# Head scores of the in-loop scoring pipeline issued once per batch of units, with SBUF freed from constants and rings to hold the extra buffers

A Trainium2 kernel in raw Bass, reviewed for correctness before it was run.

## The reference

~~~python
import numpy as np
import jax
import jax.numpy as jnp
def _softmax(x, axis=-1):
    return jax.nn.softmax(x, axis=axis)
def _gelu(x):
    return jax.nn.gelu(x, approximate=True)
def _silu(x):
    return jax.nn.silu(x)
def _sigmoid(x):
    return jax.nn.sigmoid(x)
def _layernorm(x, axis=-1, eps=1e-05):
    m = jnp.mean(x, axis=axis, keepdims=True)
    v = jnp.var(x, axis=axis, keepdims=True)
    return (x - m) / jnp.sqrt(v + eps)
def _scatter_add(tgt, idx, src, axis=0):
    return tgt.at[idx].add(src)
def _segment_sum(src, seg, n):
    return jax.ops.segment_sum(src, seg, n)
kernel_name = 'mk_gnn_preln_d1_gnn_r8_da88e5'
def setup_inputs(seed: int=0):
    np.random.seed(seed)
    _w = jnp.asarray
    def _rec_inputs():
        import jax
        import jax.numpy as jnp
        _gk = jax.random.key(seed)
        x = -0.000202 + 1 * jax.random.normal(jax.random.fold_in(_gk, 1), (12500, 128), jnp.float32)
        _s = jax.random.randint(jax.random.fold_in(_gk, 2), (200000,), 0, 12500, jnp.int32)
        _d = jax.random.randint(jax.random.fold_in(_gk, 3), (200000,), 0, 12500, jnp.int32)
        _loop = jnp.arange(12500, dtype=jnp.int32)
        src = jnp.concatenate([_s, _d, _loop])
        dst = jnp.concatenate([_d, _s, _loop])
        _o = jnp.argsort(dst, stable=True)
        src = src[_o]
        dst = dst[_o]
        edge_attr_64 = -5.3897e-05 + 0.999841 * jax.random.normal(jax.random.fold_in(_gk, 11), (412500, 64), jnp.float32)
        return (x, src, dst, edge_attr_64)
    x, src, dst, edge_attr_64 = _rec_inputs()
    def _L0_gnn_setup():
        import jax, jax.numpy as jnp
        import numpy as np
        N, E, D, DE, H = (6250, 50000, 128, 64, 8)
        EPS = 1e-05
        SLOPE = 0.2
        key = jax.random.key(seed)
        ks = jax.random.split(key, 16)
        def lin(k, fan_in, fan_out):
            return (jax.random.normal(k, (fan_in, fan_out), jnp.float32) / np.sqrt(fan_in)).astype(jnp.float32)
        return {'node_features': jax.random.normal(ks[0], (N, D), jnp.float32), 'edge_features': jax.random.normal(ks[1], (E, DE), jnp.float32), 'Wn': lin(ks[2], D, D), 'bn': jnp.zeros((D,), jnp.float32), 'Wq': lin(ks[3], D, D), 'bq': jnp.zeros((D,), jnp.float32), 'Wk': lin(ks[4], D, D), 'bk': jnp.zeros((D,), jnp.float32), 'Wv': lin(ks[5], D, D), 'bv': jnp.zeros((D,), jnp.float32), 'We': lin(ks[6], DE, D), 'be': jnp.zeros((D,), jnp.float32), 'A1': lin(ks[7], 3 * D, D), 'b1': jnp.zeros((D,), jnp.float32), 'A2': lin(ks[8], D, H), 'b2': jnp.zeros((H,), jnp.float32), 'gamma': jnp.ones((D,), jnp.float32), 'beta': jnp.zeros((D,), jnp.float32), 'edge_index': jax.random.randint(ks[9], (2, E), 0, N, dtype=jnp.int32)}
    _L0_gnn_all = _L0_gnn_setup()
    _L0_gnn_in = {k: v for k, v in _L0_gnn_all.items() if k in ('Wn', 'bn', 'Wq', 'bq', 'Wk', 'bk', 'Wv', 'bv', 'We', 'be', 'A1', 'b1', 'A2', 'b2', 'gamma', 'beta')}
    del _L0_gnn_all
    return {'x': x, 'src': src, 'dst': dst, 'edge_attr_64': edge_attr_64, 'L0_gnn_Wn': _L0_gnn_in['Wn'], 'L0_gnn_bn': _L0_gnn_in['bn'], 'L0_gnn_Wq': _L0_gnn_in['Wq'], 'L0_gnn_bq': _L0_gnn_in['bq'], 'L0_gnn_Wk': _L0_gnn_in['Wk'], 'L0_gnn_bk': _L0_gnn_in['bk'], 'L0_gnn_Wv': _L0_gnn_in['Wv'], 'L0_gnn_bv': _L0_gnn_in['bv'], 'L0_gnn_We': _L0_gnn_in['We'], 'L0_gnn_be': _L0_gnn_in['be'], 'L0_gnn_A1': _L0_gnn_in['A1'], 'L0_gnn_b1': _L0_gnn_in['b1'], 'L0_gnn_A2': _L0_gnn_in['A2'], 'L0_gnn_b2': _L0_gnn_in['b2'], 'L0_gnn_gamma': _L0_gnn_in['gamma'], 'L0_gnn_beta': _L0_gnn_in['beta']}
def reference(x, src, dst, edge_attr_64, L0_gnn_Wn, L0_gnn_bn, L0_gnn_Wq, L0_gnn_bq, L0_gnn_Wk, L0_gnn_bk, L0_gnn_Wv, L0_gnn_bv, L0_gnn_We, L0_gnn_be, L0_gnn_A1, L0_gnn_b1, L0_gnn_A2, L0_gnn_b2, L0_gnn_gamma, L0_gnn_beta):
    import jax
    import jax.numpy as jnp
    def _L0_gnn_ref(node_features, edge_features, Wn, bn, Wq, bq, Wk, bk, Wv, bv, We, be, A1, b1, A2, b2, gamma, beta, edge_index):
        import jax, jax.numpy as jnp
        import numpy as np
        N, E, D, DE, H = (6250, 50000, 128, 64, 8)
        EPS = 1e-05
        SLOPE = 0.2
        num_nodes = node_features.shape[0]
        h = node_features @ Wn + bn
        q = node_features @ Wq + bq
        k = node_features @ Wk + bk
        v = node_features @ Wv + bv
        eh = edge_features @ We + be
        src, tgt = (edge_index[0], edge_index[1])
        attn_in = jnp.concatenate([q[src], k[tgt], eh], axis=-1)
        hmid = jax.nn.leaky_relu(attn_in @ A1 + b1, SLOPE)
        scores = jax.nn.leaky_relu(hmid @ A2 + b2, SLOPE)
        w = jax.nn.softmax(scores.mean(axis=-1), axis=0)
        out = jax.ops.segment_sum(w[:, None] * v[tgt], src, num_segments=num_nodes)
        y = h + out
        mu = y.mean(axis=-1, keepdims=True)
        var = y.var(axis=-1, keepdims=True)
        return gamma * (y - mu) / jnp.sqrt(var + EPS) + beta
    edge_index = jnp.stack([src, dst])
    h = jnp.maximum(_layernorm(x, axis=-1), 0.0)
    x = x + _L0_gnn_ref(h, edge_attr_64, L0_gnn_Wn, L0_gnn_bn, L0_gnn_Wq, L0_gnn_bq, L0_gnn_Wk, L0_gnn_bk, L0_gnn_Wv, L0_gnn_bv, L0_gnn_We, L0_gnn_be, L0_gnn_A1, L0_gnn_b1, L0_gnn_A2, L0_gnn_b2, L0_gnn_gamma, L0_gnn_beta, edge_index)
    return x
_drawn_inputs = setup_inputs
def setup_inputs(seed=0):
    import zlib
    import numpy as np
    out = dict(_drawn_inputs(seed))
    spreads = {'L0_gnn_bn': (0.0, 0.1),
     'L0_gnn_bq': (0.0, 0.8),
     'L0_gnn_bk': (0.0, 0.8),
     'L0_gnn_bv': (0.0, 2.0),
     'L0_gnn_be': (0.0, 0.8),
     'L0_gnn_b1': (0.0, 0.8),
     'L0_gnn_b2': (0.0, 0.8),
     'L0_gnn_gamma': (1.0, 0.2),
     'L0_gnn_beta': (0.0, 0.1)}
    factors = {'edge_attr_64': 48.162,
     'L0_gnn_Wq': 54.797,
     'L0_gnn_Wk': 8.0,
     'L0_gnn_Wv': 64.0,
     'L0_gnn_We': 55.587,
     'L0_gnn_A1': 55.174,
     'L0_gnn_A2': 55.423}
    for name, (base, spread) in spreads.items():
        noise = np.random.default_rng([zlib.crc32(name.encode()), seed]).standard_normal(out[name].shape)
        drawn = base * np.exp(spread * noise) if base else spread * noise
        out[name] = jnp.asarray(drawn.astype(out[name].dtype))
    for name, factor in factors.items():
        out[name] = (out[name] * factor).astype(out[name].dtype)
    return out
~~~

## The kernel before

This version passed the check below.

Parts that the change does not touch are left out, as marked.

~~~python
from collections import namedtuple
from contextlib import ExitStack
import concourse.bass as bass
from concourse import mybir
P = 128
PER = 8
GE = P * PER
UNROLL = 4
COPIES = 4
HALF = PER // 2
WIN = 64
EPS = 1e-5
SLOPE = 0.2
UNIT = 4
CAPS = (16 * P, 20 * P)
FILLED = (13, 16)
TAILS = (3, 4)
CUT = 178
FIRST_PASSES = CAPS[0] // (UNIT * P)
PASSES = FIRST_PASSES + CAPS[1] // (UNIT * P)
MASKED = FIRST_PASSES - 1
DONE = 7
EARLY = 68
START = 76
PREP = 12
AHEAD = 8
QUICK = 368
BODY = 8
LEFT_BODY = 12
LEFT_RING = 6
BUNCH = 3
SOON = 8
PAIR = 2 * PASSES
RING = 8
BITS = 3
BATCH = 4
COLS = 32
SEG = 64
FIRST = 12
WHOLE = 12582912.0
ALU = mybir.AluOpType
ACT = mybir.ActivationFunctionType
# ... lines 43 to 45 left out
AX_X = mybir.AxisListType.X
AX_XY = mybir.AxisListType.XY
RMAX = bass.bass_isa.ReduceOp.max
RADD = bass.bass_isa.ReduceOp.add
# ... lines 50 to 69 left out
def gnn_layer(nc, x, src, dst, edge, Wn, bn, Wq, bq, Wk, bk, Wv, bv, We, be, A1, b1, A2, b2,
              gamma, beta, out):
    N, D = x.shape
    E, DE = edge.shape
    H = A2.shape[1]
    assert D == P and DE == P // 2 and WIN + DE == P
    FULL = E // GE
    LAST = FULL
    NG = FULL + 1
    TAIL0 = E - GE
    AGAIN = FULL * GE - TAIL0
    NT = -(-N // P)
    WIDE = N - (P - 1) * NT
    NPAD = NT * P
    NBK = NT + 1
    ROWS = tuple(NT * n + GE for n in CAPS)
    RW = 264
    U0 = D + 1
    ZROWS = -(-(N + P) // P) * P
    CH = -(-NG // P)
    NU = NT * PASSES
    SPLIT = 7 * (P // 8)
    assert MASKED * UNIT + UNIT == CAPS[0] // P and PASSES == DONE + 2
    assert E % GE and 0 < WIDE < NT and NT % 2 == 0 and WIDE % 2 == 0
    q_tab = nc.dram_tensor("q_tab", [NPAD, D], F32).ap()
    kv_tab = nc.dram_tensor("kv_tab", [NPAD, 2 * D], F32).ap()
    qb_tab = nc.dram_tensor("qb_tab", [NPAD, BITS * D], BF16).ap()
    slots_tab = [nc.dram_tensor(f"slots{h}", [ROWS[h], RW], F32).ap() for h in range(2)]
    acc = [nc.dram_tensor(f"acc{r}", [ZROWS, D], F32).ap() for r in range(COPIES)]
# ... lines 99 to 106 left out
        return h, b * CAPS[h] + (p - h * FIRST_PASSES) * (UNIT * P)
    with ExitStack() as ctx:
        def sb(name, shape, dt=F32):
            return ctx.enter_context(nc.sbuf_tensor(name, shape, dt))
        def sem(name):
            return ctx.enter_context(nc.semaphore(name))
        passed = sem("passed")
        eps = sb("eps", [P, 1])
        ident = sb("ident", [P, P])
        ident_b = sb("ident_b", [P, P], BF16)
        before_b = sb("before_b", [P, P], BF16)
        lower = sb("lower", [P, PER, PER])
        ones_b = sb("ones_b", [P, P], BF16)
        iota_f = sb("iota_f", [P, P])
        start_f = sb("start_f", [P, 2, NBK])
        slot_of = sb("slot_of", [P, 2 * UNIT])
        part = sb("part", [P, 3])
        dump = sb("dump", [P, PER])
        no_row = sb("no_row", [P, max(TAILS), RW])
        tail_mask = sb("tail_mask", [P, PER])
        h_sb = sb("h_sb", [P, NT, D])
        w2 = sb("w2", [P, D])
        win = sb("win", [P, UNROLL, 2 * D])
        a2 = sb("a2", [P, H])
        b2_rep = sb("b2_rep", [P, PER, H])
        a2_at = sb("a2_at", [P, BATCH, COLS])
        b2_at = sb("b2_at", [P, 1])
        same_edge = sb("same_edge", [P, BATCH * UNIT])
        gamma_b = sb("gamma_b", [P, D])
        beta_b = sb("beta_b", [P, D])
        base_neg = sb("base_neg", [P, CH * P])
        base_i = sb("base_i", [P, CH * P], I32)
        local_i = sb("local_i", [P, 1], I32)
        ok_i = sb("ok_i", [P, 1], I32)
        cnt = sb("cnt", [P, 2, NBK])
        score = sb("score", [P, NU * UNIT])
        NB = 4
        NSTEP = NT // NB
        assert NT % NB == 2
        with ExitStack() as st:
            def tmp(name, shape, dt=F32):
                return st.enter_context(nc.sbuf_tensor(name, shape, dt))
            def psum(name, shape):
                return st.enter_context(nc.psum_tensor(name, shape, F32))
# ... lines 151 to 209 left out
            N_FILLED = 14
            N_MADE = N_FILLED + 13
            N_READY = 12
            ON_DVE = NB - 1
            LOADS = 16
            FIRST_LOADS = 7
            LOOP_END = 16
# ... lines 217 to 223 left out
            with nc.Block() as block:
                @block.gpsimd
                def _(pool):
# ... lines 227 to 232 left out
                    nc.gpsimd.memset(dump[:], 0.0).then_inc(made, 1)
                    nc.gpsimd.memset(ones_b[:], 1.0).then_inc(made, 1)
                    nc.gpsimd.memset(win[:], 0.0).then_inc(made, 1)
                    nc.gpsimd.memset(ok_i[:], 0).then_inc(made, 1)
                    nc.gpsimd.memset(no_row[:], 0.0).then_inc(made, 1)
                    nc.gpsimd.memset(a2_at[:], 0.0).then_inc(made, 1)
                    nc.gpsimd.memset(b2_at[:], 0.0).then_inc(made, 1)
# ... lines 240 to 252 left out
                    nc.gpsimd.affine_select(out=edge_of, in_=edge_of, compare_op=ALU.is_ge, fill=0.0,
                                            base=0, pattern=[[-H, BATCH], [-COLS, UNIT]], channel_multiplier=1).then_inc(made, 1)
                    pool.wait_ge(made, N_FILLED + 6)
                    nc.gpsimd.affine_select(out=edge_of, in_=edge_of, compare_op=ALU.is_ge, fill=0.0,
                                            base=H - 1, pattern=[[H, BATCH], [COLS, UNIT]], channel_multiplier=-1).then_inc(made, 1)
                    nc.gpsimd.iota(part_i[:, 0:1], [[0, 1]], base=0, channel_multiplier=1).then_inc(made, 1)
                    nc.gpsimd.iota(part_i[:, 1:2], [[0, 1]], base=N, channel_multiplier=1).then_inc(made, 1)
                    nc.gpsimd.iota(iota_i[:], [[1, P]], base=0, channel_multiplier=0).then_inc(made, 1)
                    for h in range(2):
                        nc.gpsimd.iota(start_i[:, h, :], [[CAPS[h], NBK]], base=0, channel_multiplier=0).then_inc(made, 1)
                    nc.gpsimd.iota(slot_of_i[:], [[P, 2 * UNIT]], base=MASKED * UNIT * P, channel_multiplier=1).then_inc(made, 1)
                    pool.wait_ge(made, N_MADE)
# ... lines 265 to 281 left out
                def _(sp):
# ... lines 283 to 333 left out
                    node_steps(sp, step)
                    sp.wait_ge(b2_in, 16 * UNIT * BATCH)
                    sp.wait_ge(stored[0], 32 * (NSTEP // 2) + 32)
                    sp.wait_ge(stored[1], 32 * (NSTEP // 2))
# ... lines 338 to 423 left out
                def _(dve):
# ... lines 425 to 512 left out
                    nc.vector.tensor_copy(base_i[:], ps_w[:, 0, 0:CH * P]).then_inc(span_chain, 1)
                    nc.vector.tensor_reduce(span[:], ps_w[:, 1, 0:CH * P], AX_X, ALU.max).then_inc(span_chain, 1)
                    dve.wait_ge(span_chain, 5)
                    nc.vector.tensor_scalar(local_i[:], span[:], float(WIN - 1), None, ALU.is_le).then_inc(span_chain, 1)
# ... lines 517 to 528 left out
        LOOPS_END = UNROLL * (LAST // UNROLL)
# ... lines 530 to 533 left out
        INSIDE = DONE * NT
        def has_unit(o, i, k):
            return (not known(i)) or 0 <= i * o.units + k < o.u_total
        def past_unit(o, i, k):
            return (not known(i)) or i * o.units + k >= 0
        def unit_of(o, i, k):
            return i + k // o.units, k % o.units
        def bodies(o):
            return -(-o.u_total // o.units)
        def units_left(o, i):
            return o.units if not known(i) else min(o.units, o.u_total - i * o.units)
        def batch_size(o, i, k):
            return min(BATCH, units_left(o, i) - k // BATCH * BATCH)
        def ended(o, i, k):
            if not past_unit(o, i, k):
                return None
            i, k = unit_of(o, i, k)
            return (i, k) if k % BATCH == batch_size(o, i, k) - 1 else None
        def in_count(o, i, k):
            n = o.u_rows.shape[1]
            return i * (32 * (o.units // n)) + 32 * (k // n + 1)
        def spread_count(o, i, k):
            g = i * o.units + k
            if o.inside:
                return g + 1
            return 1 if known(i) and g < 3 else g
        def heads_count(o, i, k):
            if o.inside:
                return i * o.units + k + 3
            i, k = unit_of(o, i, k)
            return i * o.units + k // BATCH * BATCH + (batch_size(o, i, k) + 4)
        def z_count(o, i, k):
            return i * o.units + k + 2
        def batch_at(o, i, k):
            i, k = unit_of(o, i, k)
            return i * (o.units // BATCH) + k // BATCH
        def sum_count(o, i, k):
            i, k = unit_of(o, i, k)
            return i * o.units + k // BATCH * BATCH + (batch_size(o, i, k) + (3 if o.inside else 7))
        def load_unit(sp, o, r, b, p, freed):
            if freed is not None:
                sp.wait_ge(o.z_ready, freed)
                sp.sem_inc(passed, 1)
            h, row = place_of(p, b)
            sp.dma_start(o.u_rows[:, r, :, :],
                         slots_tab[h][bass.ds(row, UNIT * P), :].rearrange("(c p) f -> p c f", p=P)[:, :, D:D + U0]).then_inc(o.u_in[r], 16)
            sp.dma_start(o.q_bits[:, r, :], qb_tab[bass.ds(b * P, P), :]).then_inc(o.u_in[r], 16)
        def spread_lo(pe, o, i, k):
            g, n, r = i * o.units + k, o.ps_lo.shape[1], o.lo_b.shape[1]
            pe.wait_ge(o.lo_ready, g + 1)
            if past_unit(o, i, k - n):
                pe.wait_ge(o.one_ready, g - (n - 1))
            for c in range(UNIT):
                last = pe.matmul(o.ps_lo[:, k % n, c, :], o.lo_b[:, k % r, c:c + 1].to_broadcast([P, P]), ident_b[:],
                                 is_transpose=o.inside, start=True, stop=True)
            return last
        def make_z(pe, o, i, k):
            g, n = i * o.units + k, o.ps_z.shape[1]
            r, one = o.u_rows.shape[1], o.onehot.shape[1]
            pe.wait_ge(o.u_in[k % r], in_count(o, i, k))
            if past_unit(o, i, k - n):
                pe.wait_ge(o.mid_ready, g - (n - 1))
            for c in range(UNIT):
                pe.matmul(o.ps_z[:, k % n, c, :], o.u_rows[:, k % r, c, 1:U0], ident[:], is_transpose=True,
                          start=(c == 0), stop=False, skip_group_check=True)
            pe.wait_ge(o.one_ready, g + 1)
            for m in range(BITS):
                last = pe.matmul(o.ps_z[:, k % n, :, :].rearrange("p c e -> p (c e)"), o.q_bits[:, k % r, m * D:(m + 1) * D],
                                 o.onehot[:, k % one, :, :].rearrange("p c e -> p (c e)"), start=False,
                                 stop=(m == BITS - 1), skip_group_check=True)
            return last
        def heads(pe, o, i, k):
            g, n, m = i * o.units + k, o.mid.shape[1], k % BATCH
            pe.wait_ge(o.mid_ready, g + 1)
            if m == 0 and past_unit(o, i, k - 1):
                pe.wait_ge(o.raised_ready, batch_at(o, i, k))
            if k == 1 and o.ps_sum is o.ps_s and past_unit(o, i, -o.units):
                pe.wait_ge(o.scored, i)
            for c in range(UNIT):
                last = pe.matmul(o.ps_s[c * COLS:(c + 1) * COLS, 0:P], a2_at[:, m, :], o.mid[:, k % n, c, :],
                                 start=(m == 0), stop=(m == batch_size(o, i, k) - 1), skip_group_check=True)
            return last
        def sum_heads(pe, o, i, k):
            first = k // BATCH * BATCH
            at, w = first * UNIT, batch_size(o, i, k) * UNIT
            own = o.ps_sum is not o.ps_s
            pe.wait_ge(o.kept_ready, batch_at(o, i, k) + 1)
            if own and first == 0 and past_unit(o, i, -o.units):
                pe.wait_ge(o.scored, i)
            last = pe.matmul(o.ps_sum[:, P + at:P + at + w], o.kept[:], same_edge[:, 0:w], start=own, stop=True, skip_group_check=True)
            return last
        def raise_heads(act, o, i, k):
            first = k // BATCH * BATCH
            act.wait_ge(o.s_ready, heads_count(o, i, k))
            if past_unit(o, i, first - 1):
                act.wait_ge(o.kept_ready, batch_at(o, i, k))
            nc.scalar.activation(o.raised[:], o.ps_s[:, 0:P], ACT.Identity, bias=b2_at[:, 0:1]).then_inc(o.raised_ready, 1)
        def keep_heads(dve, o, i, k):
            first = k // BATCH * BATCH
            dve.wait_ge(o.raised_ready, batch_at(o, i, k) + 1)
            if past_unit(o, i, first - 1):
                dve.wait_ge(o.sum_made, sum_count(o, i, first - 1))
            nc.vector.scalar_tensor_tensor(o.kept[:], o.raised[:], SLOPE, o.raised[:], ALU.mult, ALU.max).then_inc(o.kept_ready, 1)
        def take_scores(dve, o, i):
            w = units_left(o, i) * UNIT
            at = bass.ds(i * (o.units * UNIT) + o.first * UNIT, w)
            dve.wait_ge(o.sum_made, sum_count(o, i, units_left(o, i) - 1))
            if o.inside:
                nc.vector.tensor_copy(score[:, at], o.ps_sum[:, P:P + w]).then_inc(o.scored, 1)
            else:
                dve.wait_ge(mask_chain, 2)
                nc.vector.tensor_tensor(score[:, at], o.ps_sum[:, P:P + w], weight[:, at], ALU.add).then_inc(o.scored, 1)
        def scale_z(act, o, i, k):
            g, n = i * o.units + k, o.low.shape[1]
# ... lines 648 to 652 left out
        def local_ids(dve, o, i, k):
            r, n = o.u_rows.shape[1], o.lo_b.shape[1]
            dve.wait_ge(o.u_in[k % r], in_count(o, i, k))
            if past_unit(o, i, k - n):
                dve.wait_ge(o.lo_spread, spread_count(o, i, k - n))
            nc.vector.tensor_copy(o.lo_b[:, k % n, :], o.u_rows[:, k % r, :, 0]).then_inc(o.lo_ready, 1)
        def one_of(dve, o, i, k):
            n = o.onehot.shape[1]
            dve.wait_ge(o.lo_spread, spread_count(o, i, k))
            if o.inside and past_unit(o, i, k - 2) and ended(o, i, k - 2):
                dve.wait_ge(o.raised_ready, batch_at(o, *ended(o, i, k - 2)) + 1)
            if past_unit(o, i, k - n):
                dve.wait_ge(o.z_ready, z_count(o, i, k - n))
# ... lines 666 to 674 left out
        with ExitStack() as st:
            def tmp(name, shape, dt=F32):
                return st.enter_context(nc.sbuf_tensor(name, shape, dt))
            def psum(name, shape):
                return st.enter_context(nc.psum_tensor(name, shape, F32))
# ... lines 680 to 686 left out
            mixed = tmp("mixed", [P, 2, PER, P])
            hot = tmp("hot", [P, 2, PER, NBK], BF16)
            twos = tmp("twos", [P, 2, HALF, NBK], BF16)
            held = tmp("held", [P, PER, NBK + PER])
            alike = tmp("alike", [P, PER, PER])
            base = tmp("base", [P, NBK])
            slot_f = tmp("slot_f", [P, UNROLL, PER])
            slot_i = tmp("slot_i", [P, UNROLL, PER], I32)
            rows = tmp("rows", [P, UNROLL, PER, RW])
            limit = tmp("limit", [P, PER])
            least = tmp("least", [P, 6])
            ps_e = psum("ps_e", [P, 2, HALF, P])
            ps_row = psum("ps_row", [P, 2, 2, 2 * D])
            ps_rank = psum("ps_rank", [P, 512])
            ps_dve = psum("ps_dve", [P, 512])
            ps_ls = psum("ps_ls", [P, 512])
            ps_s0 = ps_ls[:, 2 * P:]
            unit_made = sem("unit_made")
            o = Scores(inside=True, units=BODY, first=0, u_total=INSIDE,
                       u_rows=tmp("u_rows0", [P, RING, UNIT, U0]), q_bits=tmp("q_bits0", [P, RING, BITS * D], BF16),
                       lo_b=tmp("lo_b0", [P, 4, UNIT], BF16), onehot=tmp("onehot0", [P, 4, UNIT, P], BF16),
                       low=tmp("low0", [P, 1, UNIT, P]), mid=tmp("mid0", [P, 1, UNIT, P]),
                       raised=tmp("raised0", [P, P]), kept=tmp("kept0", [P, P]),
                       ps_lo=ps_ls[:, 0:2 * P].bitcast(BF16).rearrange("p (a c e) -> p a c e", a=1, c=UNIT),
                       ps_z=psum("ps_z0", [P, 1, UNIT, P]), ps_s=ps_s0, ps_sum=ps_s0,
                       u_in=[sem(f"u_in0_{r}") for r in range(RING)],
                       lo_ready=sem("lo_ready0"), lo_spread=unit_made, one_ready=sem("one_ready0"), z_ready=unit_made,
                       low_ready=sem("low_ready0"), mid_ready=sem("mid_ready0"), s_ready=unit_made,
                       raised_ready=sem("raised_ready0"), kept_ready=sem("kept_ready0"), sum_made=unit_made, scored=sem("scored0"))
            iota_p = ps_dve[:, 0:NBK]
            full_p = ps_dve[:, NBK:2 * NBK]
            index_in = sem("index_in")
            emptied = [sem("emptied0"), sem("emptied1")]
            early_seen = sem("early_seen")
            edges_in = [sem(f"edges_in{u}") for u in range(UNROLL)]
# ... lines 722 to 751 left out
            NSEG = len(bounds) - 1
            NQ = NT // 2
            STEADY = (QUICK - START) // UNROLL
            LAST_BODY = bodies(o) - 1
            END = units_left(o, LAST_BODY) - 1
            HELD_UP = [START + UNROLL * ((NT // 2 * p - AHEAD) // UNROLL) for p in range(DONE)]
            CHECKED = [p for p in range(DONE) if p != MASKED]
            AT_CUT = (CUT - 1 - START) // UNROLL
            EIGHT = 2 * UNROLL
            FAST = (LOOPS_END - QUICK) // EIGHT
# ... lines 762 to 783 left out
            def quick(eng, step):
                with eng.Fori(0, FAST) as i:
                    for j in range(EIGHT):
                        units = [unit_of(o, i * 3 + STEADY, 3 * j + n) for n in range(3)]
                        step(i * EIGHT + (QUICK + j), j % UNROLL, units)
            def one_body(i, step):
                for j in range(UNROLL):
                    step(i * UNROLL + START + j, j, [(i, 2 * j), (i, 2 * j + 1)])
            def last_body(step):
                for j in range(3):
                    step(LOOPS_END + j, j, [(LAST_BODY, 2 * j), (LAST_BODY, 2 * j + 1)])
            def both_steps(eng, step):
                one_body(0, step)
# ... lines 797 to 799 left out
            with nc.Block() as block:
                @block.sync
                def _(sp):
                    def load_indices(c):
                        g0, g1 = bounds[c], min(bounds[c + 1], FULL)
                        if c:
                            sp.wait_ge(index_in, 32 * c)
                        if c >= 2:
                            sp.wait_ge(index_chain, 4 * (c - 1))
                        for there, here in ((src, src_c), (dst, dst_c)):
                            sp.dma_start(here[:, c % 2, 0:g1 - g0, :], there[g0 * GE:g1 * GE].rearrange("(g p j) -> p g j", p=P, j=PER)
                                         ).then_inc(index_in, 16)
                            if c == NSEG - 1:
                                sp.dma_start(here[:, c % 2, g1 - g0:g1 - g0 + 1, :],
                                             there[TAIL0:E].rearrange("(g p j) -> p g j", p=P, j=PER)).then_inc(index_in, 16)
                    def empty(b, h):
                        sp.dma_start(slots_tab[h][bass.ds(b * CAPS[h] + FILLED[h] * P, TAILS[h] * P), :].rearrange("(p c) f -> p c f", p=P),
                                     no_row[:, 0:TAILS[h], :]).then_inc(emptied[h], 16)
                    def load_edges(s, u):
                        e0 = group_edges(s)
                        if at_least(s, UNROLL):
                            wait_turned(sp, s - UNROLL)
                            sp.sem_inc(passed, 1)
                        sp.dma_start(edges[:, u, :, 0:DE], edge[bass.ds(e0, GE), :].rearrange("(p j) f -> p j f", p=P)
                                     ).then_inc(edges_in[u], 16)
                    def load_window(s, u):
                        if at_least(s, UNROLL):
                            sp.wait_ge(rows_made, s * 2 - 2 * (UNROLL - 1))
                        sp.sem_inc(passed, 1)
                        row = sp.value_load(base_i[0:1, bass.ds(s, 1)], min_val=0, max_val=N - WIN)
# ... lines 830 to 929 left out
                def _(pool):
# ... lines 931 to 940 left out
                    with pool.If(flag):
                        nc.gpsimd.memset(rows[:, :, :, 2 * D + 1:RW], 0.0).then_inc(padded, 1)
                        one_by_one(0, UNROLL, lambda s, u: scatter(s, u, 0))
                        looped(pool, UNROLL, EARLY, lambda s, u: scatter(s, u, 0))
                        pool.wait_ge(emptied[0], 16 * NT)
                        looped(pool, EARLY, CUT - 2, lambda s, u: scatter(s, u, 0))
                        pool.wait_ge(emptied[1], 16 * NT)
                        one_by_one(CUT - 2, CUT + 2, lambda s, u: scatter(s, u, 0 if s < CUT else 1))
                        looped(pool, CUT + 2, LOOPS_END, lambda s, u: scatter(s, u, 1))
# ... lines 950 to 953 left out
                def _(pe):
# ... lines 955 to 958 left out
                            pe.wait_ge(feats_ready, s * 2)
                        for k in range(PER):
                            last = pe.transpose(ps_e[:, k // HALF, k % HALF, :], edges[:, u, k, :], ident[:])
                        return last
                    def rank(s, u):
                        pe.wait_ge(twos_ready, s + 1)
                        if at_least(s, 1):
                            pe.wait_ge(based, s)
                        for j in range(HALF):
                            pe.matmul(ps_rank[:, 0:NBK], before_b[:], twos[:, u % 2, j, :], start=(j == 0), stop=False,
                                      skip_group_check=True)
                        for j in range(HALF):
                            last = pe.matmul(ps_rank[:, NBK:2 * NBK], ones_b[:], twos[:, u % 2, j, :], start=False,
                                             stop=(j == HALF - 1), skip_group_check=True)
                        return last
                    def make_rows(s, u, k):
                        if k == 0:
                            pe.wait_ge(win_in[u], count(s, u, 16))
                        if k % 2 == 0:
                            pe.wait_ge(feats_ready, s * 2 + (k // 2 + 1))
                        if k >= 2 or at_least(s, 1):
                            pe.wait_ge(row_done, s * HALF + (k - 1))
                        for j in (2 * k, 2 * k + 1):
                            last = pe.matmul(ps_row[:, k % 2, j % 2, :], mixed[:, u % 2, j, :], win[:, u, :], start=True, stop=True)
                        if k % 2:
# ... lines 984 to 994 left out
                    def warm_step(s, u):
                        turn(s + 1, (u + 1) % UNROLL)
                        make_rows(s, u, 0)
                        make_rows(s, u, 1)
                        keep_warm()
                        keep_warm()
                        rank(s + 1, (u + 1) % UNROLL)
                        make_rows(s, u, 2)
                        make_rows(s, u, 3)
                        keep_warm()
                        keep_warm()
                    def unit(i, k):
                        if past_unit(o, i, k - 1):
                            heads(pe, o, *unit_of(o, i, k - 1))
                        if has_unit(o, i, k + 1):
                            spread_lo(pe, o, *unit_of(o, i, k + 1))
                        if ended(o, i, k - 2):
                            sum_heads(pe, o, *ended(o, i, k - 2))
                        make_z(pe, o, i, k).then_inc(unit_made, 1)
                    def both(s, u, units):
                        v, more, late = (u + 1) % UNROLL, in_group(s, 1), len(units) // 2
                        if more:
                            turn(s + 1, v)
                        make_rows(s, u, 0)
                        make_rows(s, u, 1)
                        for n in units[:late]:
# ... lines 1021 to 1024 left out
                        make_rows(s, u, 3)
                        for n in units[late:]:
                            unit(*n)
                    flag = pe.value_load(local_i[0:1, 0:1], min_val=0, max_val=1)
                    with pe.If(flag):
                        turn(0, 0)
                        rank(0, 0).then_inc(begun, 1)
                        one_by_one(0, UNROLL, step)
                        looped(pe, UNROLL, START - UNROLL, warm_step)
                        one_by_one(START - UNROLL, START, step)
                        spread_lo(pe, o, 0, 0).then_inc(unit_made, 1)
                        both_steps(pe, both)
                        heads(pe, o, LAST_BODY, END).then_inc(unit_made, 1)
                        sum_heads(pe, o, LAST_BODY, END).then_inc(unit_made, 1)
                @block.scalar
                def _(act):
                    def copy_feats(s, u):
                        wait_turned(act, s)
                        for b in range(2):
                            nc.scalar.activation(mixed[:, u % 2, HALF * b:HALF * (b + 1), :], ps_e[:, b, :, :], ACT.Copy
                                                 ).then_inc(feats_ready, 1)
                    def copy_rows(s, u, k):
                        if k == 0:
                            if at_least(s, UNROLL):
                                act.wait_ge(scattered[u], count(s, u, 16 * PER, -UNROLL))
# ... lines 1050 to 1105 left out
                def _(dve):
# ... lines 1107 to 1154 left out
                    def pick(s, u):
                        wait_ranked(dve, s)
                        if at_least(s, 1):
                            dve.wait_ge(based, s)
                        nc.vector.tensor_tensor(full_p, ps_rank[:, 0:NBK], base[:], ALU.add).then_inc(full_ready, 1)
                        dve.wait_ge(alike_ready, s + 1)
                        nc.vector.tensor_tensor(held[:, :, NBK:NBK + PER], alike[:], lower[:], ALU.mult).then_inc(held_ready, 1)
                        dve.wait_ge(full_ready, s + 1)
                        nc.vector.tensor_tensor(base[:], base[:], ps_rank[:, NBK:2 * NBK], ALU.add).then_inc(based, 1)
                        nc.vector.tensor_tensor(held[:, :, 0:NBK], full_p.rearrange("p (a b) -> p a b", a=1).to_broadcast([P, PER, NBK]),
                                                hot[:, u % 2, :, :], ALU.mult).then_inc(held_ready, 1)
# ... lines 1166 to 1177 left out
                    def count_early():
                        dve.wait_ge(based, EARLY + 1)
                        nc.vector.tensor_tensor(cnt[:, 0, :], base[:], start_f[:, 0, :], ALU.subtract).then_inc(early_seen, 1)
                        dve.wait_ge(early_seen, 1)
                        nc.vector.tensor_reduce(least[:, 3:4], cnt[:, 0, 0:NT], AX_X, ALU.max).then_inc(early_seen, 1)
                        dve.wait_ge(early_seen, 2)
                    def check_pass(p):
# ... lines 1185 to 1207 left out
                    def low_bits(n, u):
                        dve.wait_ge(q_mid, n + 1)
                        nc.vector.tensor_tensor(bits_of(u, 2), staged(u), bits_of(u, 1), ALU.subtract).then_inc(q_low, 1)
                    def place(s, u, early=False, h=0):
                        compare(s)
                        if early:
# ... lines 1214 to 1261 left out
                    with dve.If(flag):
                        nc.vector.tensor_copy(iota_p, iota_f[:, 0:NBK]).then_inc(iota_there, 1)
                        dve.wait_ge(iota_there, 1)
                        indices(0)
# ... lines 1266 to 1314 left out
                        for h in range(2):
                            nc.vector.tensor_reduce(least[:, 0:1], cnt[:, h, 0:NT], AX_X, ALU.min).then_inc(ok_chain, 1)
                            nc.vector.tensor_reduce(least[:, 1:2], cnt[:, h, :], AX_X, ALU.max).then_inc(ok_chain, 1)
                            dve.wait_ge(ok_chain, held_ok + 2)
                            nc.vector.scalar_tensor_tensor(least[:, 2:3], least[:, 0:1], float(FILLED[h] * P), least[:, 2:3], ALU.is_ge, ALU.mult
# ... lines 1320 to 1334 left out
        LEFT = -(-(NU - INSIDE) // LEFT_BODY)
# ... lines 1336 to 1346 left out
        FULL_PAIRS = WIDE // 2
# ... lines 1348 to 1371 left out
        with ExitStack() as st:
            def tmp(name, shape, dt=F32):
                return st.enter_context(nc.sbuf_tensor(name, shape, dt))
            def psum(name, shape):
                return st.enter_context(nc.psum_tensor(name, shape, F32))
# ... lines 1377 to 1388 left out
            VRING = 9
# ... lines 1390 to 1401 left out
            with ExitStack() as ps1:
                def psum1(name, shape):
                    return ps1.enter_context(nc.psum_tensor(name, shape, F32))
# ... lines 1405 to 1415 left out
            with ExitStack() as ps1:
                ps_y = ps1.enter_context(nc.psum_tensor("ps_y", [P, 2, 512], F32))
# ... lines 1418 to 1436 left out
        with ExitStack() as st:
            def tmp(name, shape, dt=F32):
                return st.enter_context(nc.sbuf_tensor(name, shape, dt))
            def psum(name, shape):
                return st.enter_context(nc.psum_tensor(name, shape, F32))
# ... lines 1442 to 1451 left out
            with ExitStack() as s1:
                def tmp1(name, shape, dt=F32):
                    return s1.enter_context(nc.sbuf_tensor(name, shape, dt))
# ... lines 1455 to 1461 left out
            with ExitStack() as s2:
                def tmp2(name, shape, dt=F32):
                    return s2.enter_context(nc.sbuf_tensor(name, shape, dt))
# ... lines 1465 to 1475 left out
            with ExitStack() as s3:
                def tmp3(name, shape, dt=F32):
                    return s3.enter_context(nc.sbuf_tensor(name, shape, dt))
# ... lines 1479 to 1486 left out
            with ExitStack() as ps2:
                sp_z = ps2.enter_context(nc.psum_tensor("sp_z", [P, 2, PER, P], F32))
                sp_e = ps2.enter_context(nc.psum_tensor("sp_e", [P, HALF, P], F32))
                sp_s = ps2.enter_context(nc.psum_tensor("sp_s", [P, 512], F32))
            with ExitStack() as ps2:
                sp_src = ps2.enter_context(nc.psum_tensor("sp_src", [P, PER, P], F32))
                sp_x = ps2.enter_context(nc.psum_tensor("sp_x", [P, PER, P], F32))
# ... lines 1494 to 1520 left out
        with nc.Block() as block:
# ... lines 1522 to 1912 left out
            def _(dve):
# ... lines 1914 to 1945 left out
                def find_first_top():
                    dve.wait_ge(mask_chain, 3)
                    nc.vector.tensor_reduce(tops[:, 0:1], score[:, 0:INSIDE * UNIT], AX_X, ALU.max).then_inc(top_found, 1)
                def find_last_top():
                    dve.wait_ge(o.scored, bodies(o))
                    nc.vector.tensor_reduce(tops[:, 1:2], score[:, INSIDE * UNIT:], AX_X, ALU.max).then_inc(top_found, 1)
                def place(i, k):
                    dve.wait_ge(v_in[k % VRING], ring_count(i, k, VRING))
# ... lines 1954 to 2002 left out
                def with_slots():
# ... lines 2004 to 2015 left out
                    dve.wait_ge(top_found, 2)
                    nc.vector.tensor_tensor(top[:], tops[:, 0:1], tops[:, 1:2], ALU.max).then_inc(top_found, 1)
                    dve.wait_ge(exp_ready, 1)
                    for k in range(BUNCH):
# ... lines 2020 to 2023 left out
                def leaky1(s, u):
                    if at_least(s, 2):
                        dve.wait_ge(sl_s, s - 1)
                    for b in range(2):
                        dve.wait_ge(sl_low_ready, s * 2 + (b + 1))
                        h0, h1 = HALF * b, HALF * (b + 1)
                        nc.vector.tensor_tensor(sl_mid[:, u % 2, h0:h1, :], sl_low[:, u % 2, h0:h1, :], sp_z[:, u % 2, h0:h1, :],
                                                ALU.max).then_inc(sl_mid_ready, 1)
                def head_sum1(s, u):
                    dve.wait_ge(sl_s, s + 1)
                    nc.vector.tensor_tensor(sl_head[:], sp_s[:, 0:PER * H].rearrange("p (j h) -> p j h", j=PER), b2_rep[:, 0:PER, :],
                                            ALU.add).then_inc(sl_scored, 1)
                    dve.wait_ge(sl_scored, s * 3 + 1)
                    nc.vector.scalar_tensor_tensor(sl_head2[:], sl_head[:], SLOPE, sl_head[:], ALU.mult, ALU.max).then_inc(sl_scored, 1)
                    dve.wait_ge(sl_scored, s * 3 + 2)
                    nc.vector.tensor_reduce(sl_score[:, bass.ds(s * PER, PER)], sl_head2[:], AX_X, ALU.add).then_inc(sl_scored, 1)
# ... lines 2040 to 2091 left out
                def with_gather():
                    group_steps(dve, step1)
                    dve.wait_ge(sl_scored, 3 * NG)
                    nc.vector.tensor_reduce(sl_top[:, 0:1], sl_score[:], AX_X, ALU.max).then_inc(sl_sums, 1)
                    dve.wait_ge(sl_sums, 4)
                    nc.vector.tensor_tensor(sl_weight[:, LAST * PER:], sl_weight[:, LAST * PER:], tail_mask[:], ALU.mult
# ... lines 2098 to 2109 left out
NAMES = ["x", "src", "dst", "edge_attr_64"] + ["L0_gnn_" + n for n in (
    "Wn", "bn", "Wq", "bq", "Wk", "bk", "Wv", "bv", "We", "be", "A1", "b1", "A2", "b2", "gamma", "beta")]
def kernel(**inputs):
# ... lines 2113 to 2117 left out
    for name in NAMES:
        a = np.ascontiguousarray(inputs[name])
        arrays[name + "_dram"] = a
        args.append(nc.dram_tensor(name + "_dram", a.shape, mybir.dt.from_np(a.dtype), kind="ExternalInput").ap())
    shape = arrays["x_dram"].shape
    args.append(nc.dram_tensor("out_dram", shape, F32, kind="ExternalOutput").ap())
# ... lines 2124 to 2127 left out
~~~

## The change

While edge groups are still being processed, the kernel scores finished units on the side. The change gathers the head matmuls of up to four units into one uninterrupted run at the end of each batch, so their accumulation in `ps_s` is no longer split by other matmuls into the same PSUM bank. `mid0` grows to `BATCH` buffers to keep the units until then. The space comes from `onehot0` (four to two), a one-column `ones_b`, and a one-row `no_row`, the last two read through broadcasts.

~~~diff
--- before.py
+++ after.py
@@ -115,15 +115,15 @@
         ident = sb("ident", [P, P])
         ident_b = sb("ident_b", [P, P], BF16)
         before_b = sb("before_b", [P, P], BF16)
         lower = sb("lower", [P, PER, PER])
-        ones_b = sb("ones_b", [P, P], BF16)
+        ones_b = sb("ones_b", [P, 1], BF16)
         iota_f = sb("iota_f", [P, P])
         start_f = sb("start_f", [P, 2, NBK])
         slot_of = sb("slot_of", [P, 2 * UNIT])
         part = sb("part", [P, 3])
         dump = sb("dump", [P, PER])
-        no_row = sb("no_row", [P, max(TAILS), RW])
+        no_row = sb("no_row", [P, 1, RW])
         tail_mask = sb("tail_mask", [P, PER])
         h_sb = sb("h_sb", [P, NT, D])
         w2 = sb("w2", [P, D])
         win = sb("win", [P, UNROLL, 2 * D])
@@ -558,9 +558,10 @@
                 return g + 1
             return 1 if known(i) and g < 3 else g
         def heads_count(o, i, k):
             if o.inside:
-                return i * o.units + k + 3
+                i, k = unit_of(o, i, k)
+                return i * o.units + k // BATCH * BATCH + (batch_size(o, i, k) + 2)
             i, k = unit_of(o, i, k)
             return i * o.units + k // BATCH * BATCH + (batch_size(o, i, k) + 4)
         def z_count(o, i, k):
             return i * o.units + k + 2
@@ -582,8 +583,10 @@
             g, n, r = i * o.units + k, o.ps_lo.shape[1], o.lo_b.shape[1]
             pe.wait_ge(o.lo_ready, g + 1)
             if past_unit(o, i, k - n):
                 pe.wait_ge(o.one_ready, g - (n - 1))
+            if o.inside and k == 3 and past_unit(o, i, -o.units):
+                pe.wait_ge(o.scored, i)
             for c in range(UNIT):
                 last = pe.matmul(o.ps_lo[:, k % n, c, :], o.lo_b[:, k % r, c:c + 1].to_broadcast([P, P]), ident_b[:],
                                  is_transpose=o.inside, start=True, stop=True)
             return last
@@ -606,13 +609,15 @@
             g, n, m = i * o.units + k, o.mid.shape[1], k % BATCH
             pe.wait_ge(o.mid_ready, g + 1)
             if m == 0 and past_unit(o, i, k - 1):
                 pe.wait_ge(o.raised_ready, batch_at(o, i, k))
-            if k == 1 and o.ps_sum is o.ps_s and past_unit(o, i, -o.units):
-                pe.wait_ge(o.scored, i)
             for c in range(UNIT):
                 last = pe.matmul(o.ps_s[c * COLS:(c + 1) * COLS, 0:P], a2_at[:, m, :], o.mid[:, k % n, c, :],
                                  start=(m == 0), stop=(m == batch_size(o, i, k) - 1), skip_group_check=True)
+            return last
+        def batch_heads(pe, o, i, k):
+            for n in range(k // BATCH * BATCH, k + 1):
+                last = heads(pe, o, i, n)
             return last
         def sum_heads(pe, o, i, k):
             first = k // BATCH * BATCH
             at, w = first * UNIT, batch_size(o, i, k) * UNIT
@@ -703,10 +708,10 @@
             ps_s0 = ps_ls[:, 2 * P:]
             unit_made = sem("unit_made")
             o = Scores(inside=True, units=BODY, first=0, u_total=INSIDE,
                        u_rows=tmp("u_rows0", [P, RING, UNIT, U0]), q_bits=tmp("q_bits0", [P, RING, BITS * D], BF16),
-                       lo_b=tmp("lo_b0", [P, 4, UNIT], BF16), onehot=tmp("onehot0", [P, 4, UNIT, P], BF16),
-                       low=tmp("low0", [P, 1, UNIT, P]), mid=tmp("mid0", [P, 1, UNIT, P]),
+                       lo_b=tmp("lo_b0", [P, 4, UNIT], BF16), onehot=tmp("onehot0", [P, 2, UNIT, P], BF16),
+                       low=tmp("low0", [P, 1, UNIT, P]), mid=tmp("mid0", [P, BATCH, UNIT, P]),
                        raised=tmp("raised0", [P, P]), kept=tmp("kept0", [P, P]),
                        ps_lo=ps_ls[:, 0:2 * P].bitcast(BF16).rearrange("p (a c e) -> p a c e", a=1, c=UNIT),
                        ps_z=psum("ps_z0", [P, 1, UNIT, P]), ps_s=ps_s0, ps_sum=ps_s0,
                        u_in=[sem(f"u_in0_{r}") for r in range(RING)],
@@ -813,9 +818,9 @@
                                 sp.dma_start(here[:, c % 2, g1 - g0:g1 - g0 + 1, :],
                                              there[TAIL0:E].rearrange("(g p j) -> p g j", p=P, j=PER)).then_inc(index_in, 16)
                     def empty(b, h):
                         sp.dma_start(slots_tab[h][bass.ds(b * CAPS[h] + FILLED[h] * P, TAILS[h] * P), :].rearrange("(p c) f -> p c f", p=P),
-                                     no_row[:, 0:TAILS[h], :]).then_inc(emptied[h], 16)
+                                     no_row[:].to_broadcast([P, TAILS[h], RW])).then_inc(emptied[h], 16)
                     def load_edges(s, u):
                         e0 = group_edges(s)
                         if at_least(s, UNROLL):
                             wait_turned(sp, s - UNROLL)
@@ -967,9 +972,9 @@
                         for j in range(HALF):
                             pe.matmul(ps_rank[:, 0:NBK], before_b[:], twos[:, u % 2, j, :], start=(j == 0), stop=False,
                                       skip_group_check=True)
                         for j in range(HALF):
-                            last = pe.matmul(ps_rank[:, NBK:2 * NBK], ones_b[:], twos[:, u % 2, j, :], start=False,
+                            last = pe.matmul(ps_rank[:, NBK:2 * NBK], ones_b[:].to_broadcast([P, P]), twos[:, u % 2, j, :], start=False,
                                              stop=(j == HALF - 1), skip_group_check=True)
                         return last
                     def make_rows(s, u, k):
                         if k == 0:
@@ -1003,10 +1008,10 @@
                         make_rows(s, u, 3)
                         keep_warm()
                         keep_warm()
                     def unit(i, k):
-                        if past_unit(o, i, k - 1):
-                            heads(pe, o, *unit_of(o, i, k - 1))
+                        if ended(o, i, k - 1):
+                            batch_heads(pe, o, *ended(o, i, k - 1))
                         if has_unit(o, i, k + 1):
                             spread_lo(pe, o, *unit_of(o, i, k + 1))
                         if ended(o, i, k - 2):
                             sum_heads(pe, o, *ended(o, i, k - 2))
@@ -1033,9 +1038,9 @@
                         looped(pe, UNROLL, START - UNROLL, warm_step)
                         one_by_one(START - UNROLL, START, step)
                         spread_lo(pe, o, 0, 0).then_inc(unit_made, 1)
                         both_steps(pe, both)
-                        heads(pe, o, LAST_BODY, END).then_inc(unit_made, 1)
+                        batch_heads(pe, o, LAST_BODY, END).then_inc(unit_made, 1)
                         sum_heads(pe, o, LAST_BODY, END).then_inc(unit_made, 1)
                 @block.scalar
                 def _(act):
                     def copy_feats(s, u):
~~~

## The check

The check is the build for the chip, then a run in the instruction-level simulator with its race detector on. The run must end, and the outputs must be finite and agree with the reference within bounds. The ways it can end:

A. it passes
B. a data race: two accesses to the same memory (SBUF, PSUM or DRAM) that nothing orders, a PSUM bank conflict among them
C. a semaphore race: a wait that different increments can meet, or an increment or clear that is not ordered with a wait and can change what the wait sees
D. deadlock or hang: instructions wait on each other for ever, whether the build finds the cycle, the simulator stops, or the run times out
E. NaN or inf turns up in an output or on the way
F. wrong values: finite, but they differ from the reference by more than the check allows
G. a read of memory that was never written or still holds another tile's data, or an access out of bounds
H. the build refuses the kernel: no space, an operand or instruction that the hardware rules do not allow, or a check of the builder such as low-precision accumulation
I. the chip stops the program with an error

## The review, before the run

**Counts on `unit_made`.** The first `spread_lo` gives 1, and `make_z` of unit g gives g+2. With e the last unit of a batch, the batch's heads now run in unit e+1, so they are covered at e+3. The new `heads_count`, first + `batch_size` + 2, equals e+3. At the end, 686 units bring the semaphore to 687, the last `batch_heads` to 688 and `sum_heads` to 689. For e = 685, `heads_count` gives 688 and `sum_count` gives 689. The last body has six units, so its second batch has two; `range(4, 6)` and `stop` at m = 1 agree. Safe.

**`mid` ring of four.** Slot k%4 was last read by heads(k-4). Those run no later than unit k, before `make_z(k)`, and mid(k) depends on that `make_z` through `scale_z`. No overwrite and no cycle: `make_z(k)` needs only mid(k-1).

**`onehot` ring of two.** `one_of(k)` waits for `z_count(k-2)` = k, while its spread wait already asks for k+1. Safe.

**Accumulation bits.** heads m=0 uses `start=True` on all four quadrants before the batch's `sum_heads` with `start=False`. The sum columns P+at are therefore clear and overwritten. Safe.

**`scored` wait.** The last sum of a body lands in unit 1 of the next. The next write to that bank is now `spread_lo` of unit 3, issued in unit 2, and it carries `pe.wait_ge(o.scored, i)`. Safe.

**Broadcasts.** `ones_b[:].to_broadcast([P, P])` as a stationary operand has the same form as `lo_b` in `spread_lo`. A DMA source may repeat, so `no_row` is legal. No other use of either is visible.

**Space.** `mid0` adds 6144 bytes per partition. `onehot0` returns 2048, `no_row` 3168 and `ones_b` 254. The net is about +674 bytes in this phase, which needs slack that the shown lines do not prove.

**The shared bank, least trusted.** `ps_ls` is 512 fp32, exactly one 2 KiB bank. `ps_lo` is its first half and `ps_s0` its second. The PSUM page of the Trainium skill states that two engines on one bank and quadrant at once collide even at disjoint columns. The code guards for this: `take_scores` and `spread_lo` touch different columns, yet a wait separates them.

Take unit k = e+1. DVE's `one_of(k)` must read `ps_lo`, since `spread_lo` waits on `one_ready` before refilling it. It is released by `dve.wait_ge(o.lo_spread, spread_count(o, i, k))`, which is unit_made ≥ k+1, met when `make_z(k-1)` completes. Its `raised_ready` wait applies only when a batch ended at k-2, which is not this unit.

PE then enters unit k with `batch_heads`. The first matmuls, heads(k-4), wait for mid_ready ≥ k-3 and for the previous batch's `raised_ready`. Both are long met, and heads(k-3) and heads(k-2) are equally free. PE's latest knowledge of DVE is one_ready ≥ k and mid_ready ≥ k-1, from `make_z(k-1)`. Neither covers `one_of(k)`. Only heads(k-1), on mid_ready ≥ k, or the later `spread_lo(k+1)`, on one_ready ≥ k+1, can do so.

Up to twelve matmuls may thus write all four quadrants of the bank while DVE reads `ps_lo` from it. Before the change only heads(k-1) ran here. Its mid wait ordered it after `one_of(k)` provided DVE issues that first. The DVE order is not shown, but the earlier version's passing fits it.

The window is real. In `quick`, `units[late:]` holds two units back to back. With 24 units over eight groups, units 8 and 20 of each trip are batch followers in the last place, so `batch_heads` directly follows `make_z(k-1)`. A wait for the batch's last mid before its first matmul would close the gap.

Chances: A 0.25, B 0.61, C 0.02, D 0.03, E 0.01, F 0.02, G 0.01, H 0.04, I 0.01.

Forecast: B

## The result

The version failed with a data race.

~~~text
PsumBankConflict: PSUM bank conflict (core 0): DVE READ(ps_ls) and the earlier PE WRITE(ps_ls) both use PSUM bank 6, partitions 0-31, and nothing orders them: the earlier instruction is PE instruction #3250 and engine DVE is only synchronized with PE instructions through #3237. Two engines may not access one 2048-byte PSUM bank within the same 32-partition quadrant at the same time, reads included and whether or not their bytes overlap (here partitions 0-31 on PE and 0-127 on DVE): the bank is one single-ported RAM per partition and the hardware does not arbitrate. On trn2 the NEFF runs to completion and NRT reports TRAINIUM_NC_ERROR_TYPE_PSUM_COLLISION (NRT_EXEC_COMPLETED_WITH_ERR, code 1004), a colliding read can return corrupted data and a colliding Activation or DVE write is mostly dropped; measured for every pairing of a PE write, an Activation read or write and a DVE read or write in one block, clean across quadrants and across banks. Order the two with a semaphore wait, or put them on different banks. (neuron-cc's scheduler fences such pairs, in a pass concourse does not run; Tile serializes the accesses to each PSUM bank.)
Prior Instruction I-9545 :  PE Matmult wait:S[mid_ready0]>=1 out=[dt.float32@ps_ls_set+256:[[512, 32], [1, 128]]] in=[dt.float32@mid0_set:[[2048, 128], [1, 128]], dt.float32@a2_at_set:[[128, 128], [1, 32]]] start_tensor_calc=True stop_tensor_calc=False tile_size=(128, 32) tile_position=(0, 0) 
Current Instruction I-14732 : DVE TensorScalarPtr wait:S[unit_made]>=4 out=[dt.bfloat16@onehot0_set:[[1024, 128], [1, 512]]] in=[dt.bfloat16@ps_ls_set:[[1024, 128], [1, 512]], dt.float32@part_set:[[3, 128], [1, 1]]] op0=AluOpType.is_equal reverse0=False op1=AluOpType.bypass reverse1=False apply_transpose=False is_tensor_scalar_addr=False is_scalar_tensor_tensor=False is_tensor_tensor_scan=False negate_second_output=False  update:S[one_ready0]++1
~~~

## The repair

A later version passed the same check. Against the failing version:

~~~diff
--- before.py
+++ after.py
@@ -601,26 +601,28 @@
                           start=(c == 0), stop=False, skip_group_check=True)
             pe.wait_ge(o.one_ready, g + 1)
             for m in range(BITS):
                 last = pe.matmul(o.ps_z[:, k % n, :, :].rearrange("p c e -> p (c e)"), o.q_bits[:, k % r, m * D:(m + 1) * D],
                                  o.onehot[:, k % one, :, :].rearrange("p c e -> p (c e)"), start=False,
                                  stop=(m == BITS - 1), skip_group_check=True)
             return last
         def heads(pe, o, i, k):
             g, n, m = i * o.units + k, o.mid.shape[1], k % BATCH
-            pe.wait_ge(o.mid_ready, g + 1)
+            if not o.inside:
+                pe.wait_ge(o.mid_ready, g + 1)
             if m == 0 and past_unit(o, i, k - 1):
                 pe.wait_ge(o.raised_ready, batch_at(o, i, k))
             for c in range(UNIT):
                 last = pe.matmul(o.ps_s[c * COLS:(c + 1) * COLS, 0:P], a2_at[:, m, :], o.mid[:, k % n, c, :],
                                  start=(m == 0), stop=(m == batch_size(o, i, k) - 1), skip_group_check=True)
             return last
         def batch_heads(pe, o, i, k):
+            pe.wait_ge(o.mid_ready, i * o.units + k + 1)
             for n in range(k // BATCH * BATCH, k + 1):
                 last = heads(pe, o, i, n)
             return last
         def sum_heads(pe, o, i, k):
             first = k // BATCH * BATCH
             at, w = first * UNIT, batch_size(o, i, k) * UNIT
             own = o.ps_sum is not o.ps_s
             pe.wait_ge(o.kept_ready, batch_at(o, i, k) + 1)
             if own and first == 0 and past_unit(o, i, -o.units):
~~~

## Which parts matter

Each of these was run through the same check:

- only the part of the repair at lines 610 to 610 (from `pe.wait_ge(o.mid_ready, g + 1)`) of the failing version: failed with a data race, as before
- only the part of the repair at lines 618 to 618 (from `for n in range(k // BATCH * BATCH, k + 1):`) of the failing version: passed the check

## Why

`ps_ls` is one PSUM bank of 512 fp32 values. Its first half is `ps_lo`, which DVE reads in `one_of`. Its second half is `ps_s0`, which PE writes in `heads`. The columns differ, but the bank is the same, so every `heads` write needs an order against every `one_of` read.

Before the change, unit k issued only the heads of unit k-1. Its first matmul stood behind `pe.wait_ge(o.mid_ready, g + 1)`, with g + 1 = k. That version passed, so this wait also placed the matmul after `one_of(k)`.

After the change, the unit that follows a batch calls `batch_heads`, which starts from the oldest unit of the batch. The wait text is unchanged but its value is not. In a batch of four, the first `heads` of the run asks only for the `mid` of the batch's first unit, three units before its last. It is already met and says nothing about the `one_of` now due.

The message names the first such place:

- **The PE matmul.** It waits for `S[mid_ready0]>=1`, reads `mid0` and `a2_at` at offset 0 and has `start_tensor_calc=True`. This is `heads` of unit 0, c = 0, the first matmul of the batch of units 0 to 3. PE issues it in unit 4.
- **The DVE instruction.** It writes `onehot0` slot 0 and shows `S[unit_made]>=4`. For unit 4, slot 4 % 2 is 0 and `z_count` of unit 2 is 4. Unit 3 would write slot 1. So this is `one_of` of unit 4.

For unit 4, DVE also waits for `spread_count` = 5 on `unit_made`, which `make_z` of unit 3 reaches. That fits "only synchronized with PE instructions through #3237". The heads come later on PE, at #3250. If waits are not numbered, the gap of 13 fits the eight transposes of `turn` and the two calls of `make_rows`, two matmuls each, that stand between.

In the other direction, before this run PE had last waited on `one_ready` and `mid_ready` in `make_z` of unit 3, for values of 4 and 3. `one_of` of unit 4 makes the fifth `one_ready`. Neither side waits for the other.

The line that repairs this is `pe.wait_ge(o.mid_ready, i * o.units + k + 1)` at the top of `batch_heads`. For the batch above it asks for 4, the `mid` of unit 3, before any matmul of the run. That is the value the old code required at the same point. Run alone, this line passed. It is a real semaphore order and so a cure, not a way of quieting the check.

The other part puts the wait in `heads` under `if not o.inside:`. Run alone it failed with a data race again, as it only takes a wait away. Once the new wait stands, the equal or smaller thresholds on the same rising semaphore are already implied, so this part is only tidying.

The rest of the change stays in the version that passed: the two-slot `onehot0`, the broadcasts of `ones_b` and `no_row`, the four-slot `mid0`, the new `heads_count` and the moved `scored` wait. None of these causes the failure.

The DVE program order of `one_of(k)` against the step that raises `mid_ready` for unit k-1 is left out. That it comes first is inferred from the versions that passed. The tool's report names one conflict. That the same gap opens after every later batch but the last, which no unit follows, is read from the code and not run.

## On a chip

Yes, if the two accesses overlap in time. The PSUM page of the Trainium skill says that a TensorE write and a VectorE read in one bank and quadrant raise `PSUM_COLLISION`, even at disjoint columns, and that the read can return wrong data; here that could corrupt a one-hot matrix and so the scores. How often they would overlap is not shown.

## The review in hindsight

The review was right in letter, bank, engines and instruction pair. The step that decided it was "PE's latest knowledge of DVE is one_ready ≥ k and mid_ready ≥ k-1, from `make_z(k-1)`. Neither covers `one_of(k)`." It set the thresholds of the first matmul in the run, not of the last, against the DVE read due at that moment. The tool's pair is exactly this with k = 4. Its suggested fix, "A wait for the batch's last mid before its first matmul", is the line that passed alone.

It argued that the window is real from the back-to-back units in `quick`. The report came earlier, in the first body, where unit 4 opens its group and other matmuls lie between. The race check asks whether anything orders the two accesses, so closeness was not needed. That is an addition, not an error.

## What to carry to other kernels

When work is postponed and issued in a batch, recompute what each of its waits proves at the new place. A threshold tied to the index of an early item may be long met by then, and any order it gave by accident against other engines may be gone. Where two tensors share a PSUM bank, list each access of the other engines that may be running or due when the batch's first instruction issues, and check that each is ordered against that instruction, not just against the last.
